# A change to a kernel

A Trainium2 kernel in raw Bass. Each change is traced through the code before it is run; then its result is given, and at the end why.

## The inputs

From the reference program:

~~~python
kernel_name = 'mk_gnn_resnorm_d1_gnn_r8_3a8f78'
_drawn_inputs = setup_inputs
def setup_inputs(seed: int=0):
    np.random.seed(seed)
    _w = jnp.asarray
    def _rec_inputs():
        import jax
        import jax.numpy as jnp
        _gk = jax.random.key(seed)
        x = -8.776e-05 + 1 * jax.random.normal(jax.random.fold_in(_gk, 1), (6250, 256), jnp.float32)
        _s = jax.random.randint(jax.random.fold_in(_gk, 2), (100000,), 0, 6250, jnp.int32)
        _d = jax.random.randint(jax.random.fold_in(_gk, 3), (100000,), 0, 6250, jnp.int32)
        _loop = jnp.arange(6250, dtype=jnp.int32)
        src = jnp.concatenate([_s, _d, _loop])
        dst = jnp.concatenate([_d, _s, _loop])
        _o = jnp.argsort(dst, stable=True)
        src = src[_o]
        dst = dst[_o]
        edge_type_16 = jax.random.randint(jax.random.fold_in(_gk, 12), (206250,), 0, 16, jnp.int32)
        edge_weight1 = jax.random.uniform(jax.random.fold_in(_gk, 13), (206250, 1), jnp.float32, 0.0, 0.999998)
        return (x, src, dst, edge_type_16, edge_weight1)
    x, src, dst, edge_type_16, edge_weight1 = _rec_inputs()
    def _L0_gnn_setup():
        import jax, jax.numpy as jnp
        import numpy as np
        N_NODES = 2500
        N_EDGES = 40000
        NUM_RELS = 16
        IN_FEAT = 256
        OUT_FEAT = 256
        key = jax.random.key(seed)
        k_h, k_w, k_n, k_s, k_d, k_r = jax.random.split(key, 6)
        h = jax.random.normal(k_h, (N_NODES, IN_FEAT), dtype=jnp.float32)
        weight = jax.random.normal(k_w, (NUM_RELS, IN_FEAT, OUT_FEAT), dtype=jnp.float32)
        norm = jax.random.uniform(k_n, (N_EDGES, 1), dtype=jnp.float32)
        src = jax.random.randint(k_s, (N_EDGES,), 0, N_NODES, dtype=jnp.int32)
        dst = jax.random.randint(k_d, (N_EDGES,), 0, N_NODES, dtype=jnp.int32)
        rel_type = jax.random.randint(k_r, (N_EDGES,), 0, NUM_RELS, dtype=jnp.int32)
        return {'h': h, 'weight': weight, 'norm': norm, 'src': src, 'dst': dst, 'rel_type': rel_type}
    _L0_gnn_all = _L0_gnn_setup()
    _L0_gnn_in = {k: v for k, v in _L0_gnn_all.items() if k in ('weight',)}
    del _L0_gnn_all
    return {'x': x, 'src': src, 'dst': dst, 'edge_type_16': edge_type_16, 'edge_weight1': edge_weight1, 'L0_gnn_weight': _L0_gnn_in['weight']}
def setup_inputs(seed=0):
    import zlib
    import numpy as np
    out = dict(_drawn_inputs(seed))
    spreads = {}
    factors = {}
    for name, (base, spread) in spreads.items():
        noise = np.random.default_rng([zlib.crc32(name.encode()), seed]).standard_normal(out[name].shape)
        drawn = base * np.exp(spread * noise) if base else spread * noise
        out[name] = jnp.asarray(drawn.astype(out[name].dtype))
    for name, factor in factors.items():
        out[name] = (out[name] * factor).astype(out[name].dtype)
    return out
~~~

## The kernel

This version passes the check below. Parts that the changes do not touch are left out, as marked.

~~~python
from contextlib import ExitStack
from itertools import count
from math import ceil, sqrt
import concourse.bass as bass
from concourse import mybir
ALU = mybir.AluOpType
ACT = mybir.ActivationFunctionType
AX_X = mybir.AxisListType.X
F32 = mybir.dt.float32
F32R = mybir.dt.float32r
I32 = mybir.dt.int32
P = 128
EPS = 1e-5
SB = 128
UNIT = 1
SPREAD = 3.9
def windows(nodes, edges):
    degree = edges / nodes
    sigma = sqrt(degree)
    tiles = ceil((degree * SB + SPREAD * sigma * sqrt(SB)) / P)
    spans = []
    for b in range(0, SB, UNIT):
        first = degree * b - SPREAD * sigma * sqrt(b)
        last = degree * (b + UNIT) + SPREAD * sigma * sqrt(b + UNIT)
        spans.append((max(0, int(first // P)), min(tiles - 1, int(last // P))))
    found = []
    for t in range(tiles):
        units = [b for b, (first, last) in enumerate(spans) if first <= t <= last]
        found.append((UNIT * units[0], UNIT * (units[-1] + 1)))
    return found
def build(nc, x, src, dst, rel, norm, weight, out):
    N, F = x.shape
    E = src.shape[0]
    R = weight.shape[0]
    KH = F // P
    NB = ceil(N / SB)
    LAST = N - (NB - 1) * SB
    WIN = windows(N, E)
    CT = len(WIN)
    CE = CT * P
    WMAX = max(end - first for first, end in WIN) * R
    GN = 512 // R
    GROUPS = SB // GN
    OPEN = 2
    RING = 15
    ROWS = 35
    BATCH = 5
    SROW = 330
    SROWS = E // SROW
    SP = 125
    SC = SROWS // SP
    TAIL = 2 * CE
    FIRST_AT, TOTAL_AT, HITS_AT = 64, 160, 192
    PAD_DST = 1 << 19
    assert NB % 2 == 1 and 2 * CT % ROWS == 0
    assert ROWS >= 2 * BATCH and CT % BATCH == 0 and GROUPS % OPEN == 0
    assert SROWS * SROW == E and SP * SC == SROWS and NB <= P and TAIL <= E
    group_tiles = []
    for g in range(GROUPS):
        hit = [t for t, (first, end) in enumerate(WIN) if first < (g + 1) * GN and end > g * GN]
        group_tiles.append((hit[0], hit[-1]))
    EVAC_LAG = 4
    SLOTS = 3
    CONVERT, TURN, COPY, KEYS, HITS, LATE = range(6)
    FIRST_PREPARE = (20, 21, 23, 25, 27, 31)
    SECOND_PREPARE = (1, 2, 4, 6, 8, 12)
    PREPARE = (16, 18, 22, 27, 29, 8)
    AHEAD = (2, 2, 2, 2, 2, 1)
    SEEK_ROW, SEEK_GATHER, SEEK_EDGE, SEEK_TURN, SEEK_TABLE = 2, 5, 10, 11, 13
    WEIGHTS_AT = {2 * n + 1: n for n in range(R)}
    WEIGHTS_BEFORE = 7
    OPTIONAL = (CT - 2, CT - 1)
    CONFIRM = 3
    PRODUCT_FROM = 4
    NORM_AT = 10
    products_after = []
    done_products = 0
    for t in range(CT):
        upto = 0 if t < PRODUCT_FROM else ceil(KH * R * (t - PRODUCT_FROM + 1) / (CT - PRODUCT_FROM))
        products_after.append(upto - done_products)
        done_products = upto
    LAST_PRODUCTS = [2 if PRODUCT_FROM <= t < PRODUCT_FROM + KH * R // 2 else 0 for t in range(CT)]
    DIRECT = 4
    ET = 125
    NT = E // ET
    NR = 125
    NN = N // NR
    assert NT * ET == E and NN * NR == N and KH * P == F and ET <= P
    acc = nc.dram_tensor("acc", [N, F], F32, kind="Internal").ap()
    tail = nc.dram_tensor("tail", [4, TAIL + CE], I32, kind="Internal").ap()
    norm_i = norm.rearrange("e a -> (e a)").bitcast(I32)
    with ExitStack() as ctx:
        def sb(name, shape, dt=F32):
            return ctx.enter_context(nc.sbuf_tensor(name, shape, dt))
        fast = ExitStack()
        def sbf(name, shape, dt=F32):
            return fast.enter_context(nc.sbuf_tensor(name, shape, dt))
        def sem(name):
            return ctx.enter_context(nc.semaphore(name))
# ... lines 100 to 119 left out
        raw_f = sb("raw_f", [CT, 3, P])
        meta = sb("meta", [P, SLOTS, 4, CT])
        idx = sb("idx", [P, SLOTS, CT], I32)
        key_a = sb("key_a", [P, CT])
        key = sb("key", [P, SLOTS, CT])
# ... lines 125 to 134 left out
        spread = sb("spread", [P, RING, WMAX])
# ... lines 136 to 148 left out
        a_hi = sbf("a_hi", [P, 2, KH, R, SB], F32R)
        a_lo = sbf("a_lo", [P, 2, KH, R, SB], F32R)
# ... lines 151 to 175 left out
        ps_a = ctx.enter_context(nc.psum_tensor("ps_a", [P, OPEN, KH, GN * R], F32))
        ps_m = ctx.enter_context(nc.psum_tensor("ps_m", [P, 512], F32))
        ps_i = ctx.enter_context(nc.psum_tensor("ps_i", [P, 512], F32))
        ps_z = ctx.enter_context(nc.psum_tensor("ps_z", [P, 2, 512], F32))
        ps_f = ps_m[:, 256:512]
        iota = ps_i[:, 0:WMAX]
# ... lines 182 to 222 left out
        keys_made = sem("keys_made")
        spreads_made = sem("spreads_made")
        tiles_summed = sem("tiles_summed")
        a_upper_made = sem("a_upper_made")
        products_made = sem("products_made")
        own_rows_in = sem("own_rows_in")
# ... lines 229 to 237 left out
        count_ended = sem("count_ended")
        rstd_made = sem("rstd_made")
        key_steps = sem("key_steps")
        window_bases_made = sem("window_bases_made")
        window_widths_made = sem("window_widths_made")
        columns_made = sem("columns_made")
        optional_rows_in = sem("optional_rows_in")
        optional_hits_ready = sem("optional_hits_ready")
        optional_hits_summed = sem("optional_hits_summed")
        w_upper_made = sem("w_upper_made")
        w_lower_made = sem("w_lower_made")
        a_lower_made = sem("a_lower_made")
        rows_in = [sem(f"rows_in{t}") for t in range(CT)]
        weights_in = [sem(f"weights_in{n}") for n in range(2)]
        block = ctx.enter_context(nc.Block())
        G = slice(0, ET)
        def wait(eng, s, b, per, more):
            if b * per + more > 0:
                eng.wait_ge(s, b * per + more)
        def blocks(eng, one):
            for k in range(NB + 2):
                one(k, k < NB, 1 <= k <= NB, 2 <= k)
        def rows_slot(b, t):
            return (b * CT + t) % ROWS
        def ring_slot(b, t):
            return (b * CT + t) % RING
        def fast_sync(sp):
            def load_edges(first, arrays):
                for a, v in enumerate(arrays):
                    sp.dma_start(raw[:, a, :], v[bass.ds(first, CE)].rearrange("(j p) -> j p", p=P)).then_inc(
                        edges_in, 16)
            def raw_left(b):
                sp.wait_ge(edges_converted, b)
                sp.wait_ge(edges_turned, b)
            def load_weights(n):
                if n >= 2:
                    sp.wait_ge(w_lower_made, n - 1)
                sp.dma_start(w_raw[:, n % 2, :, :], weight[n, :, :].rearrange("(k p) n -> p k n", p=P)).then_inc(
                    weights_in[n % 2], 16)
# ... lines 277 to 292 left out
            load_edges(sp.value_load(first_i[0:1, 2:3], min_val=0, max_val=E - CE), edges)
            for a, v in enumerate(edges):
                sp.dma_start(tail[a, 0:TAIL].rearrange("(p e) -> p e", p=64),
                             v[E - TAIL:E].rearrange("(p e) -> p e", p=64)).then_inc(tail_written, 16)
# ... lines 297 to 308 left out
            for b in range(NB - 4, NB):
# ... lines 310 to 316 left out
                sp.wait_ge(rows_normalised, b)
                rows_of = min(SB, N - b * SB)
                sp.dma_start(out[(b - 1) * SB:b * SB, :], z_out[:, :]).then_inc(rows_out, 16)
                sp.dma_start(xr[0:rows_of, :], x[b * SB:b * SB + rows_of, :]).then_inc(own_rows_in, 16)
# ... lines 321 to 323 left out
        def fast_pool(pool):
            pool.memset(ident[:, :], 0.0).then_inc(constants_made, 1)
            pool.iota(bound_row[:, :], [[SB, NB]], base=0, channel_multiplier=0,
                      allow_small_or_imprecise_dtypes=True).then_inc(constants_made, 1)
            pool.iota(bound_col[:, :], [[0, 1]], base=0, channel_multiplier=SB,
                      allow_small_or_imprecise_dtypes=True).then_inc(constants_made, 1)
            pool.wait_ge(constants_made, 3)
# ... lines 331 to 333 left out
            pool.memset(pad_i[:, 1, :], PAD_DST).then_inc(padding_made, 1)
            pool.iota(block_base[:, :], [[SB * R, NB + 1]], base=0, channel_multiplier=0,
                      allow_small_or_imprecise_dtypes=True).then_inc(constants_made, 1)
            pool.iota(col_iota[:, :], [[1, WMAX]], base=0, channel_multiplier=0,
                      allow_small_or_imprecise_dtypes=True).then_inc(constants_made, 1)
            for width, t0, t1 in runs([(end - first) * R for first, end in WIN]):
                pool.memset(win_width[:, t0:t1], float(width)).then_inc(window_widths_made, 1)
            gathered = [pool.alloc_register(f"gathered{t}") for t in OPTIONAL]
            def gather(b, t):
                index = direct_idx[:, t:t + 1] if b == 0 and t < DIRECT else idx[:, b % SLOTS, t:t + 1]
                pool.indirect_dma_start(rows[:, rows_slot(b, t), :], None, x,
                                        bass.IndirectOffsetOnAxis(ap=index, axis=0)).then_inc(
                                            rows_in[t], 16)
            def confirm():
                for t, arrived in zip(OPTIONAL, gathered):
                    pool.wait_ge(rows_in[t], arrived)
                pool.sem_inc(optional_rows_in, 1)
            def gather_block(b, sums, products, rows_):
                if not sums:
                    return
                for t in range(CT):
                    if b == 0 and t == 0:
                        pool.wait_ge(direct_idx_in, 16)
                    if t == (DIRECT if b == 0 else 0):
                        wait(pool, keys_made, b, 1, 1)
                    if t % BATCH == 0:
                        wait(pool, tiles_summed, b, CT, t + BATCH - ROWS)
                    if t == CONFIRM and b > 0:
                        confirm()
                    if b == 0:
                        if t == SEEK_GATHER:
                            pool.wait_ge(hit_row_made, 1)
                            pool.indirect_dma_start(hit_dst[0:NB, :], None, dst.rearrange("(r e) -> r e", e=SROW),
                                                    bass.IndirectOffsetOnAxis(ap=hit_row_i[0:NB, :], axis=0),
                                                    bounds_check=SROWS - 1, oob_is_err=False).then_inc(hit_row_in, 16)
                        gather(b, t)
                        if t in OPTIONAL:
                            pool.reg_mov(gathered[OPTIONAL.index(t)], 16)
                    elif t in OPTIONAL:
                        n = OPTIONAL.index(t)
                        if n == 0:
                            wait(pool, optional_hits_ready, b, 1, 0)
                        edges = pool.value_load(late_hits[0:1, b % SLOTS, n:n + 1], min_val=0, max_val=P)
                        with pool.If(edges > 0):
                            gather(b, t)
                            pool.reg_add(gathered[n], gathered[n], 16)
                    else:
                        gather(b, t)
            blocks(pool, gather_block)
            confirm()
        def fast_vector(dve):
            seek_step = count(1)
            def done(ins):
                ins.then_inc(seek_steps, 1)
                dve.wait_ge(seek_steps, next(seek_step))
            def seek_samples():
                dve.wait_ge(samples_in, 16)
                done(dve.tensor_copy(sample[0:SP, :], sample_i[0:SP, :]))
                for c in range(SC):
                    dve.tensor_scalar(below[0:SP, c, :], bound_row[0:SP, :], sample[0:SP, c:c + 1], None,
                                      ALU.is_gt).then_inc(samples_compared, 1)
            B = slice(0, NB)
            def seek_row():
                dve.wait_ge(samples_counted, 1)
                done(dve.tensor_scalar(hit_row[B, :], ps_f[B, 0:1], -1.0, 0.0, ALU.add, ALU.max))
                dve.tensor_copy(hit_row_i[B, :], hit_row[B, :]).then_inc(hit_row_made, 1)
            def seek_edge():
                dve.wait_ge(hit_row_in, 16)
                done(dve.tensor_scalar(hit_cmp[B, :], hit_dst[B, :], bound_col[B, :], None, ALU.is_lt))
                done(dve.reduce_sum(hit_cnt[B, :], hit_cmp[B, :], axis=AX_X))
                dve.scalar_tensor_tensor(out=first_edge[B, :], in0=hit_row[B, :], scalar=float(SROW),
                                         in1=hit_cnt[B, :], op0=ALU.mult, op1=ALU.add).then_inc(first_edge_made, 1)
            def seek_table():
                dve.wait_ge(first_edge_turned, 1)
                done(dve.tensor_scalar(first_row[0:1, 0:NB - 1], ps_f[0:1, FIRST_AT:FIRST_AT + NB - 1], float(E - CE),
                                       None, ALU.min))
                done(dve.tensor_scalar(first_row[0:1, NB - 1:NB], ps_f[0:1, FIRST_AT + NB - 1:FIRST_AT + NB],
                                       float(-(E - TAIL)), 0.0, ALU.add, ALU.max))
                dve.tensor_copy(first_i[0:1, :], first_row[0:1, :]).then_inc(first_edges_ready, 1)
            def keys(b):
                k = b % SLOTS
                wait(dve, edges_copied, b, 1, 1)
                m = meta[:, k, :, :]
                dve.tensor_copy(idx[:, k, :], m[:, 0, :]).then_inc(keys_made, 1)
                dve.scalar_tensor_tensor(out=key_a[:, :], in0=m[:, 1, :], scalar=float(R), in1=m[:, 2, :],
                                         op0=ALU.mult, op1=ALU.add).then_inc(key_steps, 1)
                wait(dve, key_steps, b, 5, 1)
                base = block_base[:, b:b + 1]
                dve.scalar_tensor_tensor(out=key[:, k, :], in0=key_a[:, :], scalar=base, in1=win_base[:, :],
                                         op0=ALU.subtract, op1=ALU.subtract).then_inc(key_steps, 1)
                wait(dve, key_steps, b, 5, 2)
                dve.tensor_tensor(key_in[:, :], key[:, k, :], win_width[:, :], ALU.is_lt).then_inc(key_steps, 1)
                wait(dve, key_steps, b, 5, 3)
                wait(dve, optional_hits_summed, b, 1, -1)
                dve.scalar_tensor_tensor(out=key_hit[:, :], in0=key[:, k, :], scalar=0.0, in1=key_in[:, :],
                                         op0=ALU.is_ge, op1=ALU.mult).then_inc(key_steps, 1)
                wait(dve, key_steps, b, 5, 4)
                dve.reduce_sum(hits[:, :], key_hit[:, :], axis=AX_X).then_inc(key_steps, 1)
                wait(dve, key_steps, b, 5, 5)
                dve.tensor_tensor(total[:, :], total[:, :], hits[:, :], ALU.add).then_inc(blocks_counted, 1)
            def convert_hits(b):
                wait(dve, optional_hits_summed, b, 1, 0)
                dve.tensor_copy(late_hits[0:1, b % SLOTS, :], ps_f[0:1, HITS_AT:HITS_AT + len(OPTIONAL)]).then_inc(
                    optional_hits_ready, 1)
            def normalise(b):
# ... lines 439 to 442 left out
                dve.tensor_tensor(z[:, :], z_own[:, :], ps_z[:, b % 2, F:2 * F], ALU.add).then_inc(residual_added, 1)
                wait(dve, residual_added, b, 1, -1)
                dve.bn_stats(z_stat[:, :], z[:, :]).then_inc(variance_steps, 1)
                wait(dve, variance_steps, b, 2, -3)
                dve.bn_aggr(z_mv[:, :], z_stat[:, :]).then_inc(variance_steps, 1)
                wait(dve, deviation_made, b, 1, -1)
                dve.reciprocal(z_rstd[:, :], z_std[:, :]).then_inc(rstd_made, 1)
                wait(dve, rstd_made, b, 1, -1)
                wait(dve, rows_out, b, 16, -32)
                dve.tensor_scalar(z_out[:, :], z[:, :], z_mv[:, 0:1], z_rstd[:, :],
                                  ALU.subtract, ALU.mult).then_inc(rows_normalised, 1)
            def lower_part(b, g):
                for h in range(KH):
                    wait(dve, a_upper_made, b, GROUPS * KH, KH * g + h + 1)
                    at_g = slice(g * GN, (g + 1) * GN)
                    dve.tensor_tensor(a_lo[:, b % 2, h, :, at_g],
                                      ps_a[:, g % OPEN, h, :].rearrange("p (n r) -> p r n", r=R),
                                      a_hi[:, b % 2, h, :, at_g].bitcast(F32), ALU.subtract).then_inc(
                                          a_lower_made, 1)
            def tile_block(b, sums, products, rows_):
                for t in range(CT):
                    if sums:
                        slot = ring_slot(b, t)
                        if not products and t in WEIGHTS_AT:
                            n = WEIGHTS_AT[t]
                            dve.wait_ge(w_upper_made, n + 1)
                            dve.tensor_tensor(w_parts[:, n, :, 1, :], w_raw[:, n % 2, :, :],
                                              w_parts[:, n, :, 0, :].bitcast(F32), ALU.subtract).then_inc(w_lower_made, 1)
                        for ahead in prepared(b, t, KEYS):
                            keys(ahead)
                        for ahead in prepared(b, t, LATE):
                            convert_hits(ahead)
                        if not products and t in seek:
                            seek[t]()
                        first, end = WIN[t]
                        wait(dve, tiles_summed, b, CT, t + 1 - RING)
                        dve.tensor_scalar(spread[:, slot, 0:(end - first) * R], iota[:, 0:(end - first) * R],
                                          key[:, b % SLOTS, t:t + 1], meta[:, b % SLOTS, 3, t:t + 1],
                                          ALU.is_equal, ALU.mult).then_inc(spreads_made, 1)
                    for g in range(GROUPS):
                        due = group_tiles[g][1] + EVAC_LAG + 1
                        if sums and t == due:
                            lower_part(b, g)
                        if products and t == due - CT:
                            lower_part(b - 1, g)
                    if rows_ and t == NORM_AT:
                        normalise(b)
            for base, t0, t1 in runs([first * R for first, _ in WIN]):
                dve.memset(win_base[:, t0:t1], float(base)).then_inc(window_bases_made, 1)
            dve.memset(total[:, :], 0.0).then_inc(window_bases_made, 1)
            dve.memset(ones[:, :], 1.0).then_inc(columns_made, 1)
            dve.memset(eps_col[:, :], EPS).then_inc(columns_made, 1)
            dve.wait_ge(window_bases_made, len(runs([first for first, _ in WIN])) + 1)
            dve.wait_ge(window_widths_made, len(runs([end - first for first, end in WIN])))
            dve.wait_ge(constants_made, 6)
            dve.tensor_copy(iota, col_iota[:, :]).then_inc(columns_made, 1)
            keys(0)
            dve.wait_ge(columns_made, 3)
            seek_samples()
            seek = {SEEK_ROW: seek_row, SEEK_EDGE: seek_edge, SEEK_TABLE: seek_table}
            blocks(dve, tile_block)
            dve.wait_ge(blocks_counted, NB + 1)
            dve.sem_inc(count_ended, 1)
            dve.wait_ge(flag_steps, 1)
            dve.tensor_scalar(flag_f[:, :], ps_f[0:1, TOTAL_AT:TOTAL_AT + 1], float(E), None,
                              ALU.not_equal).then_inc(flag_steps, 1)
            dve.wait_ge(flag_steps, 2)
            dve.tensor_copy(flag_i[:, :], flag_f[:, :]).then_inc(flag_steps, 1)
        def runs(values):
            starts = [n for n, v in enumerate(values) if n == 0 or v != values[n - 1]]
            return [(values[n], n, m) for n, m in zip(starts, starts[1:] + [len(values)])]
        def prepared(b, t, step):
            if b == 0:
                return [1] if t == FIRST_PREPARE[step] else []
            found = [2] if b == 1 and t == SECOND_PREPARE[step] else []
            if t == PREPARE[step] and 3 <= b + AHEAD[step] <= NB:
                found.append(b + AHEAD[step])
            return found
        def fast_scalar(act):
            def convert_edges(b):
                wait(act, edges_in, b, 64, 64)
                wait(act, edges_turned, b, 1, 0)
                act.activation(raw_f[:, :, :], raw[:, 0:3, :], ACT.Copy).then_inc(edges_converted, 1)
            def copy_edges(b):
                k = b % SLOTS
                wait(act, edges_turned, b, 1, 1)
                wait(act, spreads_made, b, CT, -2 * CT)
                act.activation(meta[:, k, :, :], ps_m[:, 0:4 * CT].rearrange("p (a t) -> p a t", a=4),
                               ACT.Copy).then_inc(edges_copied, 1)
            def evacuate(b, g):
                wait(act, tiles_summed, b, CT, group_tiles[g][1] + 1)
                if g == 0:
                    wait(act, products_made, b, 1, -1)
                for h in range(KH):
                    act.activation(a_hi[:, b % 2, h, :, g * GN:(g + 1) * GN],
                                   ps_a[:, g % OPEN, h, :].rearrange("p (n r) -> p r n", r=R),
                                   ACT.Copy).then_inc(a_upper_made, 1)
            def tile_block(b, sums, products, rows_):
                for t in range(CT):
                    if sums:
                        if not products and t in WEIGHTS_AT:
                            n = WEIGHTS_AT[t]
                            act.wait_ge(weights_in[n % 2], 16 * (n // 2 + 1))
                            act.activation(w_parts[:, n, :, 0, :], w_raw[:, n % 2, :, :], ACT.Copy).then_inc(
                                w_upper_made, 1)
                        for ahead in prepared(b, t, CONVERT):
                            convert_edges(ahead)
                        for ahead in prepared(b, t, COPY):
                            copy_edges(ahead)
                    for g in range(GROUPS):
                        due = group_tiles[g][1] + EVAC_LAG
                        if sums and t == due:
                            evacuate(b, g)
                        if products and t == due - CT:
                            evacuate(b - 1, g)
                    if rows_ and t == NORM_AT:
                        if b == 2:
                            act.wait_ge(columns_made, 2)
                        wait(act, variance_steps, b, 2, -2)
                        act.activation(z_std[:, :], z_mv[:, 1:2], ACT.Sqrt, bias=eps_col[:, :]).then_inc(
                            deviation_made, 1)
            convert_edges(0)
            copy_edges(0)
            blocks(act, tile_block)
        def fast_tensor(pe):
            def seek_count():
                pe.wait_ge(columns_made, 2)
                pe.wait_ge(edges_copied, 1)
                pe.wait_ge(samples_compared, SC)
                for c in range(SC):
                    ins = pe.matmul(ps_f[0:NB, 0:1], below[0:SP, c, :], ones[0:SP, :], start=c == 0,
                                    stop=c == SC - 1)
                ins.then_inc(samples_counted, 1)
            def seek_turn():
                pe.wait_ge(first_edge_made, 1)
                pe.transpose(ps_f[0:1, FIRST_AT:FIRST_AT + NB], first_edge[0:NB, :], ident[0:NB, 0:NB]).then_inc(
                    first_edge_turned, 1)
            def sum_hits(b):
                wait(pe, key_steps, b, 5, 4)
                wait(pe, optional_hits_ready, b, 1, -1)
                pe.matmul(ps_f[0:1, HITS_AT:HITS_AT + len(OPTIONAL)], ones[:, :],
                          key_hit[:, OPTIONAL[0]:OPTIONAL[-1] + 1], start=True, stop=True).then_inc(optional_hits_summed, 1)
            def turn_edges(b):
                wait(pe, edges_converted, b, 1, 1)
                wait(pe, edges_copied, b, 1, 0)
                if b == 1:
                    pe.wait_ge(first_edges_ready, 1)
                wait(pe, optional_hits_ready, b, 1, -1)
                for a in range(4):
                    v = raw_f[:, a, :] if a < 3 else raw[:, a, :].bitcast(F32)
                    ins = pe.transpose(ps_m[:, a * CT:(a + 1) * CT], v, ident[0:CT, 0:CT])
                ins.then_inc(edges_turned, 1)
            def product(b, n):
                r, h = n // KH, n % KH
                if n == 0:
                    if b == 1:
                        pe.wait_ge(w_lower_made, R)
                    wait(pe, a_lower_made, b, GROUPS * KH, 0)
                    wait(pe, residual_added, b, 1, -2)
                zk, ak = ps_z[:, (b + 1) % 2, :], (b + 1) % 2
                pe.matmul(zk, a_hi[:, ak, h, r, :], w_parts[:, r, h, :, :].rearrange("p a f -> p (a f)"),
                          start=n == 0, stop=False, skip_group_check=True)
                ins = pe.matmul(zk[:, 0:F], a_lo[:, ak, h, r, :], w_parts[:, r, h, 0, :],
                                start=False, stop=n == KH * R - 1, skip_group_check=True)
                if n == KH * R - 1:
                    ins.then_inc(products_made, 1)
            def tile_block(b, sums, products, rows_):
                n = 0
                for t in range(CT):
                    if sums:
                        slot = ring_slot(b, t)
                        for ahead in prepared(b, t, TURN):
                            turn_edges(ahead)
                        for ahead in prepared(b, t, HITS):
                            sum_hits(ahead)
                        if t == SEEK_TURN and not products:
                            seek_turn()
                        wait(pe, spreads_made, b, CT, t + 1)
                        if t in OPTIONAL:
                            wait(pe, optional_rows_in, b, 1, 1)
                        else:
                            wait(pe, rows_in[t], b, 16, 16)
                        first, end = WIN[t]
                        groups = [g for g in range(GROUPS) if first < (g + 1) * GN and end > g * GN]
                        for h in range(KH):
                            for g in groups:
                                if group_tiles[g][0] == t:
                                    wait(pe, a_lower_made, b, GROUPS * KH, KH * (g - OPEN) + h + 1)
                            for g in groups:
                                begin, stop = max(first, g * GN), min(end, (g + 1) * GN)
                                ins = pe.matmul(
                                    ps_a[:, g % OPEN, h, (begin - g * GN) * R:(stop - g * GN) * R],
                                    rows[:, rows_slot(b, t), h * P:(h + 1) * P],
                                    spread[:, slot, (begin - first) * R:(stop - first) * R],
                                    start=group_tiles[g][0] == t, stop=False, skip_group_check=True)
                        ins.then_inc(tiles_summed, 1)
                    if products:
                        for _ in range((LAST_PRODUCTS if b == NB - 1 else products_after)[t]):
                            product(b, n)
                            n += 1
            pe.wait_ge(constants_made, 4)
            turn_edges(0)
            seek_count()
            blocks(pe, tile_block)
            pe.wait_ge(count_ended, 1)
            pe.matmul(ps_f[0:1, TOTAL_AT:TOTAL_AT + 1], total[:, :], ones[:, :], start=True, stop=True).then_inc(
                flag_steps, 1)
        def uncounted(eng):
            eng.wait_ge(flag_steps, 3)
            return eng.value_load(flag_i[0:1, 0:1], min_val=0, max_val=1)
        def general_sync(sp):
            sp.dma_start(acc, x).then_inc(acc_filled, 16)
# ... lines 655 to 674 left out
        def general_pool(pool):
            pool.memset(earlier[:, :], 1.0).then_inc(constants_made, 1)
            pool.iota(rel_iota[:, :], [[1, R]], base=0, channel_multiplier=0,
                      allow_small_or_imprecise_dtypes=True).then_inc(constants_made, 1)
            pool.wait_ge(constants_made, 8)
# ... lines 680 to 685 left out
            with pool.Fori(0, NT) as i:
                pool.wait_ge(tile_edges_in, i * 64 + 64)
                pool.sem_inc(ticks, 1)
                pool.indirect_dma_start(g_rows[G, :], None, x, bass.IndirectOffsetOnAxis(ap=g_src[G, :], axis=0),
                                        bounds_check=last_row, oob_is_err=False).then_inc(src_rows_in, 16)
                pool.indirect_dma_start(g_cur[G, :], None, acc, bass.IndirectOffsetOnAxis(ap=g_dst[G, :], axis=0),
# ... lines 692 to 698 left out
        def general_vector(dve):
            dve.wait_ge(constants_made, 9)
            with dve.Fori(0, NT) as i:
                c = i * 11
                def done(ins):
                    ins.then_inc(general_steps, 1)
                dve.wait_ge(tile_edges_in, i * 64 + 64)
                done(dve.tensor_copy(g_dstf[G, :], g_dst[G, :]))
# ... lines 707 to 723 left out
                for r in range(R):
                    dve.wait_ge(relation_multiplied, i * R + r + 1)
                    if r == 0:
                        dve.tensor_scalar(g_y[G, :], ps_r[G, r % 2, 0:F], g_mask[G, r:r + 1], None,
                                          ALU.mult).then_inc(relation_added, 1)
                    else:
                        dve.wait_ge(relation_added, i * R + r)
                        dve.scalar_tensor_tensor(out=g_y[G, :], in0=ps_r[G, r % 2, 0:F], scalar=g_mask[G, r:r + 1],
                                                 in1=g_y[G, :], op0=ALU.mult, op1=ALU.add).then_inc(relation_added, 1)
                dve.wait_ge(sums_made, i + 1)
                dve.wait_ge(dst_rows_in, i * 16 + 16)
# ... lines 735 to 737 left out
            L = slice(0, NR)
            with dve.Fori(0, NN) as t:
# ... lines 740 to 750 left out
                dve.tensor_scalar(n_out[L, :], g_rows[L, :], n_mv[L, 0:1], n_rstd[L, :],
                                  ALU.subtract, ALU.mult).then_inc(general_steps, 1)
                dve.wait_ge(general_steps, c + 4)
                dve.sem_inc(norm_rows_made, 1)
        def general_scalar(act):
            with act.Fori(0, NT) as i:
                act.wait_ge(messages_turned, i * 3 + 2)
                act.activation(g_msgT[:, :, 0:ET], ps_t[:, :, 0:ET], ACT.Copy).then_inc(messages_copied, 1)
            with act.Fori(0, NN) as t:
                act.wait_ge(norm_variance_made, t + 1)
                act.activation(n_std[0:NR, :], n_mv[0:NR, 1:2], ACT.Sqrt, bias=eps_col[0:NR, :]).then_inc(
                    norm_deviation_made, 1)
        def general_tensor(pe):
            pe.wait_ge(general_weights_in, 16)
            with pe.Fori(0, NT) as i:
# ... lines 766 to 771 left out
                for r in range(R):
                    if r >= 2:
                        pe.wait_ge(relation_added, i * R + r - 1)
                    for k in range(KH):
                        ins = pe.matmul(ps_r[G, r % 2, 0:F], g_msgT[:, k, 0:ET], w_sb[:, r, k, :],
                                        start=k == 0, stop=k == KH - 1)
                    ins.then_inc(relation_multiplied, 1)
                pe.wait_ge(relation_added, i * R + R)
                pe.matmul(ps_s[G, :], g_eq[G, 0:ET], g_y[G, :], start=True, stop=True).then_inc(sums_made, 1)
        @block.sync
        def _(sp):
            fast_sync(sp)
            with sp.If(uncounted(sp) == 1):
                general_sync(sp)
        @block.gpsimd
        def _(pool):
            fast_pool(pool)
            with pool.If(uncounted(pool) == 1):
                general_pool(pool)
        @block.vector
        def _(dve):
            fast_vector(dve)
            with dve.If(uncounted(dve) == 1):
                general_vector(dve)
        @block.scalar
        def _(act):
            fast_scalar(act)
            with act.If(uncounted(act) == 1):
                general_scalar(act)
        @block.tensor
        def _(pe):
            fast_tensor(pe)
            with pe.If(uncounted(pe) == 1):
                general_tensor(pe)
_INS = ["x", "src", "dst", "edge_type_16", "edge_weight1", "L0_gnn_weight"]
def kernel(**inputs):
# ... lines 808 to 812 left out
    for name in _INS:
        a = np.ascontiguousarray(inputs[name])
        arrays[f"in_{name}"] = a
        args.append(nc.dram_tensor(f"in_{name}", a.shape, mybir.dt.from_np(a.dtype), kind="ExternalInput").ap())
    out = nc.dram_tensor("out", inputs["x"].shape, F32, kind="ExternalOutput").ap()
# ... lines 818 to 820 left out
~~~

## The check

Each version is built for the chip and then run in the instruction-level simulator with its race detector on. The run must end, and the outputs must be finite and agree with the reference within bounds. A version can fail by a data race, a semaphore race, a deadlock, NaN or inf, wrong values, a read of memory that it has not written, or a refusal by the build. The simulator fills memory that was never written with NaN and refuses most reads of bytes that still belong to an earlier tile.

## Change 1, to the kernel above

~~~diff
--- before.py
+++ after.py
@@ -44,7 +44,8 @@
     OPEN = 2
     RING = 15
     ROWS = 35
-    BATCH = 5
+    BATCH_ENDS = (4, 9, 13, 17, 22, 26, 30, 34)
+    BATCHES = len(BATCH_ENDS)
     SROW = 330
     SROWS = E // SROW
     SP = 125
@@ -52,8 +53,8 @@
     TAIL = 2 * CE
     FIRST_AT, TOTAL_AT, HITS_AT = 64, 160, 192
     PAD_DST = 1 << 19
-    assert NB % 2 == 1 and 2 * CT % ROWS == 0
-    assert ROWS >= 2 * BATCH and CT % BATCH == 0 and GROUPS % OPEN == 0
+    assert NB % 2 == 1 and ROWS == CT
+    assert BATCH_ENDS[-1] == CT - 1 and GROUPS % OPEN == 0
     assert SROWS * SROW == E and SP * SC == SROWS and NB <= P and TAIL <= E
     group_tiles = []
     for g in range(GROUPS):
@@ -247,7 +248,8 @@
         w_upper_made = sem("w_upper_made")
         w_lower_made = sem("w_lower_made")
         a_lower_made = sem("a_lower_made")
-        rows_in = [sem(f"rows_in{t}") for t in range(CT)]
+        batch_in = [sem(f"batch_in{i}") for i in range(BATCHES)]
+        late_in = [sem(f"late_in{t}") for t in OPTIONAL]
         weights_in = [sem(f"weights_in{n}") for n in range(2)]
         block = ctx.enter_context(nc.Block())
         G = slice(0, ET)
@@ -257,6 +259,12 @@
         def blocks(eng, one):
             for k in range(NB + 2):
                 one(k, k < NB, 1 <= k <= NB, 2 <= k)
+        def batch_of(t):
+            return next(i for i, end in enumerate(BATCH_ENDS) if t <= end)
+        def batch_at(t):
+            return next((i for i, end in enumerate(BATCH_ENDS) if t == (BATCH_ENDS[i - 1] + 1 if i else 0)), None)
+        def through(t):
+            return batch_of(t) + 1 if t >= 0 else batch_of(t + CT) + 1 - BATCHES
         def rows_slot(b, t):
             return (b * CT + t) % ROWS
         def ring_slot(b, t):
@@ -343,10 +351,10 @@
                 index = direct_idx[:, t:t + 1] if b == 0 and t < DIRECT else idx[:, b % SLOTS, t:t + 1]
                 pool.indirect_dma_start(rows[:, rows_slot(b, t), :], None, x,
                                         bass.IndirectOffsetOnAxis(ap=index, axis=0)).then_inc(
-                                            rows_in[t], 16)
+                                            late_in[OPTIONAL.index(t)] if t in OPTIONAL else batch_in[batch_of(t)], 16)
             def confirm():
-                for t, arrived in zip(OPTIONAL, gathered):
-                    pool.wait_ge(rows_in[t], arrived)
+                for s, arrived in zip(late_in, gathered):
+                    pool.wait_ge(s, arrived)
                 pool.sem_inc(optional_rows_in, 1)
             def gather_block(b, sums, products, rows_):
                 if not sums:
@@ -356,8 +364,8 @@
                         pool.wait_ge(direct_idx_in, 16)
                     if t == (DIRECT if b == 0 else 0):
                         wait(pool, keys_made, b, 1, 1)
-                    if t % BATCH == 0:
-                        wait(pool, tiles_summed, b, CT, t + BATCH - ROWS)
+                    if batch_at(t) is not None:
+                        wait(pool, tiles_summed, b, BATCHES, batch_at(t) + 1 - BATCHES)
                     if t == CONFIRM and b > 0:
                         confirm()
                     if b == 0:
@@ -452,13 +460,12 @@
                 dve.tensor_scalar(z_out[:, :], z[:, :], z_mv[:, 0:1], z_rstd[:, :],
                                   ALU.subtract, ALU.mult).then_inc(rows_normalised, 1)
             def lower_part(b, g):
-                for h in range(KH):
-                    wait(dve, a_upper_made, b, GROUPS * KH, KH * g + h + 1)
-                    at_g = slice(g * GN, (g + 1) * GN)
-                    dve.tensor_tensor(a_lo[:, b % 2, h, :, at_g],
-                                      ps_a[:, g % OPEN, h, :].rearrange("p (n r) -> p r n", r=R),
-                                      a_hi[:, b % 2, h, :, at_g].bitcast(F32), ALU.subtract).then_inc(
-                                          a_lower_made, 1)
+                wait(dve, a_upper_made, b, GROUPS, g + 1)
+                at_g = slice(g * GN, (g + 1) * GN)
+                dve.tensor_tensor(a_lo[:, b % 2, :, :, at_g],
+                                  ps_a[:, g % OPEN, :, :].rearrange("p k (n r) -> p k r n", r=R),
+                                  a_hi[:, b % 2, :, :, at_g].bitcast(F32), ALU.subtract).then_inc(
+                                      a_lower_made, 1)
             def tile_block(b, sums, products, rows_):
                 for t in range(CT):
                     if sums:
@@ -475,10 +482,13 @@
                         if not products and t in seek:
                             seek[t]()
                         first, end = WIN[t]
-                        wait(dve, tiles_summed, b, CT, t + 1 - RING)
-                        dve.tensor_scalar(spread[:, slot, 0:(end - first) * R], iota[:, 0:(end - first) * R],
-                                          key[:, b % SLOTS, t:t + 1], meta[:, b % SLOTS, 3, t:t + 1],
-                                          ALU.is_equal, ALU.mult).then_inc(spreads_made, 1)
+                        if batch_at(t) is not None:
+                            wait(dve, tiles_summed, b, BATCHES, through(BATCH_ENDS[batch_of(t)] - RING))
+                        ins = dve.tensor_scalar(spread[:, slot, 0:(end - first) * R], iota[:, 0:(end - first) * R],
+                                                key[:, b % SLOTS, t:t + 1], meta[:, b % SLOTS, 3, t:t + 1],
+                                                ALU.is_equal, ALU.mult)
+                        if t in BATCH_ENDS:
+                            ins.then_inc(spreads_made, 1)
                     for g in range(GROUPS):
                         due = group_tiles[g][1] + EVAC_LAG + 1
                         if sums and t == due:
@@ -526,17 +536,16 @@
             def copy_edges(b):
                 k = b % SLOTS
                 wait(act, edges_turned, b, 1, 1)
-                wait(act, spreads_made, b, CT, -2 * CT)
+                wait(act, spreads_made, b, BATCHES, -2 * BATCHES)
                 act.activation(meta[:, k, :, :], ps_m[:, 0:4 * CT].rearrange("p (a t) -> p a t", a=4),
                                ACT.Copy).then_inc(edges_copied, 1)
             def evacuate(b, g):
-                wait(act, tiles_summed, b, CT, group_tiles[g][1] + 1)
+                wait(act, tiles_summed, b, BATCHES, through(group_tiles[g][1]))
                 if g == 0:
                     wait(act, products_made, b, 1, -1)
-                for h in range(KH):
-                    act.activation(a_hi[:, b % 2, h, :, g * GN:(g + 1) * GN],
-                                   ps_a[:, g % OPEN, h, :].rearrange("p (n r) -> p r n", r=R),
-                                   ACT.Copy).then_inc(a_upper_made, 1)
+                act.activation(a_hi[:, b % 2, :, :, g * GN:(g + 1) * GN],
+                               ps_a[:, g % OPEN, :, :].rearrange("p k (n r) -> p k r n", r=R),
+                               ACT.Copy).then_inc(a_upper_made, 1)
             def tile_block(b, sums, products, rows_):
                 for t in range(CT):
                     if sums:
@@ -597,7 +606,7 @@
                 if n == 0:
                     if b == 1:
                         pe.wait_ge(w_lower_made, R)
-                    wait(pe, a_lower_made, b, GROUPS * KH, 0)
+                    wait(pe, a_lower_made, b, GROUPS, 0)
                     wait(pe, residual_added, b, 1, -2)
                 zk, ak = ps_z[:, (b + 1) % 2, :], (b + 1) % 2
                 pe.matmul(zk, a_hi[:, ak, h, r, :], w_parts[:, r, h, :, :].rearrange("p a f -> p (a f)"),
@@ -617,17 +626,19 @@
                             sum_hits(ahead)
                         if t == SEEK_TURN and not products:
                             seek_turn()
-                        wait(pe, spreads_made, b, CT, t + 1)
-                        if t in OPTIONAL:
+                        i = batch_at(t)
+                        if i is not None:
+                            wait(pe, spreads_made, b, BATCHES, i + 1)
+                            sure = 16 * (min(BATCH_ENDS[i] + 1, OPTIONAL[0]) - t)
+                            wait(pe, batch_in[i], b, sure, sure)
+                        if t == OPTIONAL[0]:
                             wait(pe, optional_rows_in, b, 1, 1)
-                        else:
-                            wait(pe, rows_in[t], b, 16, 16)
                         first, end = WIN[t]
                         groups = [g for g in range(GROUPS) if first < (g + 1) * GN and end > g * GN]
+                        for g in groups:
+                            if group_tiles[g][0] == t:
+                                wait(pe, a_lower_made, b, GROUPS, g - OPEN + 1)
                         for h in range(KH):
-                            for g in groups:
-                                if group_tiles[g][0] == t:
-                                    wait(pe, a_lower_made, b, GROUPS * KH, KH * (g - OPEN) + h + 1)
                             for g in groups:
                                 begin, stop = max(first, g * GN), min(end, (g + 1) * GN)
                                 ins = pe.matmul(
@@ -635,7 +646,8 @@
                                     rows[:, rows_slot(b, t), h * P:(h + 1) * P],
                                     spread[:, slot, (begin - first) * R:(stop - first) * R],
                                     start=group_tiles[g][0] == t, stop=False, skip_group_check=True)
-                        ins.then_inc(tiles_summed, 1)
+                        if t in BATCH_ENDS:
+                            ins.then_inc(tiles_summed, 1)
                     if products:
                         for _ in range((LAST_PRODUCTS if b == NB - 1 else products_after)[t]):
                             product(b, n)
~~~

### Trace

**Step 1. Hunks in order.**
- Constants: `BATCH` becomes `BATCH_ENDS` (8 batches); the asserts become `ROWS == CT` and `BATCH_ENDS[-1] == CT - 1`.
- Semaphores: `rows_in[t]` becomes `batch_in[i]` plus `late_in` for `OPTIONAL`.
- Helpers: `batch_of`, `batch_at`, `through`.
- Pool: `gather` target, `confirm`, and the `tiles_summed` wait per batch, all for `rows`.
- DVE `lower_part`: one `tensor_tensor` over both `h`, two PSUM banks, one `a_lower_made`.
- DVE spreads: one ring wait per batch, one `spreads_made` per batch.
- ACT: `copy_edges` wait rescaled; `evacuate` is one activation over two banks.
- PE: `product` wait rescaled; spread and row waits at batch starts; `a_lower_made` wait ahead of the `h` loop; `tiles_summed` per batch.

**Step 2. Constants.** N=6250 and E=206250 give degree 33, sigma 5.745, NB=49. Tiles = ceil((4224+253.5)/128) = ceil(34.98) = 35, so CT=35=ROWS and the asserts hold (NB odd, GROUPS=4, OPEN=2). GN=32. Group first tiles: 0, 929.3/128→7, 1932.8/128→15, 2948.5/128→23. Last tiles: 1182.7/128→9, 2291/128→17, 3387.5/128→26, 34. So `group_tiles` = (0,9), (7,17), (15,26), (23,34), and each last tile is a batch end. Batch starts are 0, 5, 10, 14, 18, 23, 27, 31.

**Step 3. Is the spread ring protected?** The wait is `8b + through(end-15)`:
- end 4: tile -11 = 24, batch 5, value 8b-2.
- end 9: tile 29, value 8b-1.
- end 13: tile 33, value 8b.
- end 17: tile 2, value 8b+1.
- ends 22, 26, 30, 34: tiles 7, 11, 15, 19, values 8b+2, +3, +4, +5.

Each value covers the last tile whose slot the batch overwrites, hence all earlier ones. `tiles_summed` rises on the last matmul of tile `end`, and matmuls complete in program order.

**Step 4. Rows and their semaphores.** Pool at batch i waits for `8b + i + 1 - 8`, so batch i of block b-1 is summed before its slots (slot = t now) are rewritten. Several gathers share `batch_in[i]`. Could PE pass on partial completions? PE waits for `sure*(b+1)`: sizes 5,5,4,4,5,4,4 give 80,80,64,64,80,64,64, and the last is 16*(33-31)=32. Those are all the increments ever issued up to block b, because block b+1's gathers of batch i are issued only after PE has finished batch i of block b. The value therefore needs every DMA in full, which meets the Trainium skill's DMA warning on semaphores shared by DMAs in flight. Tiles 33 and 34 use `late_in`, with registers counting 16 per issued gather, and `confirm` waits for both. PE waits `optional_rows_in` at t=33, ahead of 34. This closes.

**Step 5. Spread visibility.** `spreads_made` rises only on the last `tensor_scalar` of a batch. Does that cover the earlier ones? The skill's PSUM page calls the VectorE queue strict FIFO, and the vector page says a next op does not start until the pipe empties, except when it is not held; an increment fires at completion. The batch-final write trails the earlier ones on one pipeline. The order of two completions is slightly less explicit than for PE, but nothing printed contradicts it. `copy_edges` waits `8b-16`, meaning all spreads of block b-3, the last user of that `meta` slot.

**Step 6. PSUM groups.** Evacuation waits `through(last)`: 2, 4, 6, 8, each exactly the batch end. PE at a group's first tile waits `4b+g-1`: g=0 gives 4b-1 (group 2 of the previous block), g=1 gives 4b, g=2 gives 4b+1, g=3 gives 4b+2. Each is the previous holder of slot g%2. DVE waits `a_upper_made` 4b+g+1, so ACT and DVE no longer meet in the two banks. `product` waits 4b, which is all four groups of block b-1. `a_hi` reuse still has `products_made` at g=0.

**Step 7. Operand legality.** `ps_a[:, g % OPEN, :, :]` as `p k r n` has free dims (512,2),(1,16),(16,32) beside the partition dim; `a_hi` and `a_lo` have (2048,2),(128,16),(1,32). Three free dims fit the tensor_tensor layout of three 3-D patterns, partitions being carried separately. The size is 1024 fp32 across two banks; the skill's advanced-details page allows one instruction to read multiple banks. One input is in PSUM, the other in SBUF. Shapes agree.

**Step 8. Can coarse waits close a cycle?** DVE runs `lower_part` at t=14, 22, 31 and at t=4 of the next block.
- t=14: needs `tiles_summed` 8b+2 through ACT; spreads through tile 9 were signalled. PE tile 15 sits in batch 3, signalled at 17, after t=14.
- t=22: the spread of tile 22 is issued and signalled first; needs 8b+4 (tile 17). PE batch 5 needs `a_lower_made` 4b+2 and spreads to 26; both follow.
- t=31: needs 8b+6 (tile 26), signalled at 26.
- t=4, next block: needs all 8 batches of the old block; spreads to 34 were signalled.

PE's product at t=4 needs that last part; DVE reaches it after waiting only 8b-2.

**Step 9. Mid-batch preparation.** Block 0: PE turns at 21 inside batch 4 (spreads 22), DVE wants keys at 25: open. PE hits at 27 come before the batch 6 wait; DVE converts at 31. Block 1: PE turns at 2 needs spreads 4, DVE keys at 6; hits at 8 need spreads 9, DVE converts at 12. Middle blocks: turn at 18 needs only batch 3, keys at 27; hits at 29 need spreads 30, used at t=8 one block later. All acyclic. Weights: DVE at t=31 needs ACT past `evacuate(0,2)` at t=30, which needs tile 26: available.

**Step 10. Optional rows.** PE t=33 of block b needs `confirm` in Pool block b+1, t=3. Before it Pool waits `keys_made` b+2 (done in block b at latest) and `tiles_summed` 8b+1. DVE at t=10 of block b+1 waits 8(b+1), needing that confirm, which does not need DVE t=10. Block 48 uses the final `confirm()`. In block 49, `due - CT` is 3 and 4, with values 8·49 and 4·49 reachable.

**Step 11. Unseen lines.** Hidden parts of `fast_sync` and `normalise` might count on the rescaled semaphores; the printed lines show no such use.

**Step 12. Weighing.** No fault was found. The riskiest access is the read by PE of spreads signalled once per batch; `if t in BATCH_ENDS: ins.then_inc(spreads_made, 1)` on the in-order vector queue closes it. For rows, `wait(pe, batch_in[i], b, sure, sure)` demands the full sum. The forecast is a pass.

Verdict before the run: it passes the check (chance of passing: 87 in 100).

### Result

The version deadlocked.

~~~text
DeadlockException: Deadlock detected!
simulate(): machine quiescent with 20 timeline(s) still parked — deadlock:
  core 0 I-12636: parked on SemWait { wait: SyncWait { sync_type: semaphore, id: 175, ant_name: Some("weights_in1"), wait_mode: sem_ge_imm, wait_value: Some(64), wait_reg: None }, receive_overhead_ns: 8 }
  core 0 I-1286: parked on SemWait { wait: SyncWait { sync_type: semaphore, id: 137, ant_name: Some("keys_made"), wait_mode: sem_ge_imm, wait_value: Some(2), wait_reg: None }, receive_overhead_ns: 8 }
  core 0 I-13565: parked on SemWait { wait: SyncWait { sync_type: semaphore, id: 138, ant_name: Some("spreads_made"), wait_mode: sem_ge_imm, wait_value: Some(3), wait_reg: None }, receive_overhead_ns: 12 }
  core 0 I-73: parked on SemWait { wait: SyncWait { sync_type: semaphore, id: 131, ant_name: Some("first_edges_ready"), wait_mode: sem_ge_imm, wait_value: Some(1), wait_reg: None }, receive_overhead_ns: 0 }
  core 0 I-8448: parked on SemWait { wait: SyncWait { sync_type: semaphore, id: 130, ant_name: Some("first_edge_turned"), wait_mode: sem_ge_imm, wait_value: Some(1), wait_reg: None }, receive_overhead_ns: 7 }
[cut]
~~~

## Trying a fix

The message, cut after five of 20 parked timelines, shows two waits that feed each other. In block 0 PE enters batch 2 (tiles 10 to 13) at t=10 and waits for `spreads_made` 3. That count now comes from `if t in BATCH_ENDS:`, after tile 13's spread. DVE at t=13 first runs `seek_table`, which waits for `first_edge_turned` 1. PE gives it in `seek_turn` at t=11, behind its own wait. The waits for `first_edges_ready`, `keys_made` 2 and `weights_in1` 64 (ACT, weight 7) hang behind, the last likely through left-out loads. The per-batch count set it off. With the table left at 13, the turn must precede PE's batch 2 wait: `SEEK_TURN` 10 does this and needs only DVE's `seek_edge` at t=10. Steps 8 and 9 leave the seek out; the other printed seeks form no such cycle.

~~~diff
--- before.py
+++ after.py
@@ -68,5 +68,5 @@
     PREPARE = (16, 18, 22, 27, 29, 8)
     AHEAD = (2, 2, 2, 2, 2, 1)
-    SEEK_ROW, SEEK_GATHER, SEEK_EDGE, SEEK_TURN, SEEK_TABLE = 2, 5, 10, 11, 13
+    SEEK_ROW, SEEK_GATHER, SEEK_EDGE, SEEK_TURN, SEEK_TABLE = 2, 5, 10, 10, 13
     WEIGHTS_AT = {2 * n + 1: n for n in range(R)}
     WEIGHTS_BEFORE = 7
~~~

At t=10 PE calls `seek_turn` ahead of `wait(pe, spreads_made, b, BATCHES, i + 1)`. DVE's `seek_edge` at t=10 needs the Pool gather from t=5 and no later PE work, and block 0's ring wait for batch 2, which comes after it, is zero. So the table at t=13 is fed and batch 2 is signalled. The remaining risk is a fault the deadlock hid: a race over spreads signalled once per batch, or a left-out line counting on a rescaled semaphore. Chance of passing: 80 in 100.

The patched version passed the check.

The run confirms the cure: the check passes with no deadlock, though the patched version was not run on a chip. All of the batching stays. The move adds no wait that batch 2 did not already imply, since DVE signals the spread of tile 13 after `seek_edge`. That weights reach ACT behind the parked load was a guess at left-out lines, marked likely.

## Why change 1 failed

An engine's program blocks at an unmet semaphore wait, so nothing placed behind that wait can feed the engine it waits for. Before the change PE at tile 10 asked for 11 spreads, which DVE issued before `seek_table`. A chip was not run, but the Trainium skill's hang page lists unsatisfiable semaphore waits as a cause of hangs, so it would hang too.

The trace in hindsight. Step 9 went wrong. It said "All acyclic" after checking the turn, key and hit steps, and then checked one weight step, yet it never visited the seek chain `SEEK_ROW, SEEK_GATHER, SEEK_EDGE, SEEK_TURN, SEEK_TABLE = 2, 5, 10, 11, 13`. Step 8 tested cycles only at the `lower_part` trips and PE's product at t=4. Step 2 already listed the batch starts 10 and 14; setting 11 and 13 between them would have exposed the fault.

Step 5 leaned on strict FIFO and the pipeline flush for completion order, and admitted that this was less explicit. The vector page warns that a DRAIN is not a visibility fence for a same-engine read. That did not cause this result, and the patched version passed with the spreads signalled once per batch. The slot, group and semaphore counts in steps 2, 3, 4 and 6 recount correctly.

To carry over. When a per-tile semaphore becomes per-batch, list every cross-engine handshake that either engine makes between the batch's first and last tile, one-time startup steps included. For each one, check that the waiting engine's side is not queued behind the batch wait while the signalling engine needs it, directly or through another engine, before the batch-end increment.
